# A change to a kernel

A Trainium2 kernel in raw Bass. Each change is traced through the code before it is run; then its result is given, and at the end why.

## The inputs

From the reference program:

~~~python
kernel_name = 'mk_conv_seq_d1_conv_nchw256_r2_f9725c'
_drawn_inputs = setup_inputs
def setup_inputs(seed: int=0):
    np.random.seed(seed)
    _w = jnp.asarray
    def _rec_inputs():
        import jax
        import jax.numpy as jnp
        _gk = jax.random.key(seed)
        x = -0.0002928 + 1 * jax.random.normal(jax.random.fold_in(_gk, 1), (4, 128, 32, 32), jnp.float32)
        return x
    x = _rec_inputs()
    def _L0_conv_setup():
        import jax, jax.numpy as jnp
        import numpy as np
        DIM = 128
        GROUPS = 32
        EPS = 1e-06
        key = jax.random.key(seed)
        ks = jax.random.split(key, 7)
        B, C, H, W = (4, DIM, 32, 32)
        s = 1.0 / np.sqrt(C)
        return {'x': jax.random.normal(ks[0], (B, C, H, W), dtype=jnp.float32), 'gamma': jnp.ones((C,), dtype=jnp.float32), 'beta': jnp.zeros((C,), dtype=jnp.float32), 'w_qkv': jax.random.normal(ks[1], (3 * C, C), dtype=jnp.float32) * s, 'b_qkv': jnp.zeros((3 * C,), dtype=jnp.float32), 'w_proj': jax.random.normal(ks[2], (C, C), dtype=jnp.float32) * s, 'b_proj': jnp.zeros((C,), dtype=jnp.float32)}
    _L0_conv_all = _L0_conv_setup()
    _L0_conv_in = {k: v for k, v in _L0_conv_all.items() if k in ('gamma', 'beta', 'w_qkv', 'b_qkv', 'w_proj', 'b_proj')}
    del _L0_conv_all
    return {'x': x, 'L0_conv_gamma': _L0_conv_in['gamma'], 'L0_conv_beta': _L0_conv_in['beta'], 'L0_conv_w_qkv': _L0_conv_in['w_qkv'], 'L0_conv_b_qkv': _L0_conv_in['b_qkv'], 'L0_conv_w_proj': _L0_conv_in['w_proj'], 'L0_conv_b_proj': _L0_conv_in['b_proj']}
def setup_inputs(seed=0):
    import zlib
    import numpy as np
    out = dict(_drawn_inputs(seed))
    spreads = {'L0_conv_gamma': (1.0, 0.2),
     'L0_conv_beta': (0.0, 0.1),
     'L0_conv_b_qkv': (0.0, 0.1),
     'L0_conv_b_proj': (0.0, 0.1)}
    factors = {}
    for name, (base, spread) in spreads.items():
        noise = np.random.default_rng([zlib.crc32(name.encode()), seed]).standard_normal(out[name].shape)
        drawn = base * np.exp(spread * noise) if base else spread * noise
        out[name] = jnp.asarray(drawn.astype(out[name].dtype))
    for name, factor in factors.items():
        out[name] = (out[name] * factor).astype(out[name].dtype)
    return out
~~~

## The kernel

This version passes the check below. Parts that the changes do not touch are left out, as marked.

~~~python
from contextlib import ExitStack
import math
import concourse.bass as bass
from concourse import mybir
ALU = mybir.AluOpType
ACT = mybir.ActivationFunctionType
F32 = mybir.dt.float32
BF16 = mybir.dt.bfloat16
F16 = mybir.dt.float16
U32 = mybir.dt.uint32
AX_X = mybir.AxisListType.X
P = 128
B = 4
N = 1024
GROUP = 4
EPS = 1e-6
HALF = 512
TILES = N // P
CT = HALF // P
G = B * TILES
SLOTS = 2
RING = 4
PT_RING = 6
LAG = 4
LAST = G - 1
Z_BOUND = math.sqrt(GROUP * N)
T_MAX = 2.0
C_PER_A = P * Z_BOUND
V_MAX = 4.0
FIRST_WARM = 5
SECOND_WARM = 3
WARM_UP = 4
KEEP_WARM = 4
TINY = 1e-30
G_TINY = 1e-12
LOG2_P = 10
def attention_block(nc, x, gamma, beta, w_qkv, b_qkv, w_proj, b_proj, out):
    x_d = x.rearrange("b c h w -> b c (h w)")
    out_d = out.rearrange("b c h w -> b c (h w)")
    col = lambda v: v.rearrange("(c a) -> c a", a=1)
    with ExitStack() as ctx:
        def sb(name, shape, dt=F32):
            return ctx.enter_context(nc.sbuf_tensor(name, shape, dt))
        def pb(name, shape, dt=F32):
            return ctx.enter_context(nc.psum_tensor(name, shape, dt))
        def sem(name):
            return ctx.enter_context(nc.semaphore(name))
        x_sb = sb("x_sb", [P, B * N])
        wqkv_sb = sb("wqkv_sb", [P, 3, P])
        wp_sb = sb("wp_sb", [P, P])
        gamma_c = sb("gamma_c", [P, 1])
        beta_c = sb("beta_c", [P, 1])
# ... lines 53 to 59 left out
        bq_c = sb("bq_c", [P, 1])
        bv_c = sb("bv_c", [P, 1])
        bp_c = sb("bp_c", [P, 1])
        ident32 = sb("ident32", [P, P])
# ... lines 64 to 72 left out
        wpT = sb("wpT", [P, P])
        a_raw = sb("a_raw", [P, P])
        w_raw = sb("w_raw", [P, P])
# ... lines 76 to 89 left out
        w_lo = sb("w_lo", [P, P], F16)
        esc = sb("esc", [P, 1])
        neg_esc = sb("neg_esc", [P, 1])
        bn = sb("bn", [P, B, 2, 6])
        bn_seen = sb("bn_seen", [P, 1])
        chan_mv = sb("chan_mv", [P, B, 2])
        dev = sb("dev", [P, B])
        var_in = sb("var_in", [P, B])
        neg_mean = sb("neg_mean", [P, B])
        var_eps = sb("var_eps", [P, B])
        rstd = sb("rstd", [P, B])
        rg = sb("rg", [P, B])
        z32 = sb("z32", [P, N])
# ... lines 103 to 108 left out
        row_max = sb("row_max", [P, G])
        exp_bias = sb("exp_bias", [P, G])
# ... lines 111 to 115 left out
        ident16 = sb("ident16", [P, P], F16)
        oT_sb = sb("oT_sb", [P, 2, P])
        out_sb = sb("out_sb", [P, B * N])
        scores = pb("scores", [P, SLOTS, N])
        o_ps = pb("o_ps", [P, 2, HALF])
        misc = pb("misc", [P, 2, HALF])
        x_first = [sem("x_first0"), sem("x_first1")]
        x_rest = [sem(f"x_rest{b}") for b in range(1, B)]
        wqk_loaded = sem("wqk_loaded")
        wv_loaded = sem("wv_loaded")
        wp_loaded = sem("wp_loaded")
        gcol_loaded = sem("gcol_loaded")
# ... lines 128 to 130 left out
        gmax_safe = sem("gmax_safe")
# ... lines 132 to 136 left out
        c_loaded = sem("c_loaded")
# ... lines 138 to 142 left out
        half_ready = sem("half_ready")
        a_psum = sem("a_psum")
        c_psum = sem("c_psum")
        wpT_psum = sem("wpT_psum")
        w_psum = sem("w_psum")
# ... lines 148 to 162 left out
        amax_all = sem("amax_all")
# ... lines 164 to 167 left out
        wpT_ready = sem("wpT_ready")
        wraw_ready = sem("wraw_ready")
# ... lines 170 to 188 left out
        z_second = sem("z_second")
# ... lines 190 to 194 left out
        vlo_ready = sem("vlo_ready")
        scores_ready = sem("scores_ready")
        max_ready = sem("max_ready")
        bias_ready = sem("bias_ready")
        exp_ready = sem("exp_ready")
        phi_ready = sem("phi_ready")
        plo_ready = sem("plo_ready")
# ... lines 202 to 207 left out
        ident16_ready = sem("ident16_ready")
# ... lines 209 to 214 left out
        def stat(b, which):
            return o_ps[:, b, 3 * P + which:3 * P + which + 1] if b < 2 else misc[:, which, 0:1]
        def turned_half(g, which):
            return scores[:, g % SLOTS, which * HALF:(which + 1) * HALF].bitcast(F16)
        def z_part(b, half):
            return b * 2 + half if b else 1
        def t_part(b, half):
            return b * 2 + half + 2
        def wait(eng, s, value):
            if value > 0:
                eng.wait_ge(s, value)
        block = ctx.enter_context(nc.Block())
        @block.sync
        def _(sp):
            w_d = w_qkv.rearrange("(t o) c -> o t c", t=3)
            sp.dma_start(gamma_c[:], col(gamma)).then_inc(gcol_loaded, 16)
            sp.dma_start(x_sb[:, 0:HALF], x_d[0, :, 0:HALF]).then_inc(x_first[0], 16)
            sp.dma_start(wp_sb[:], w_proj).then_inc(wp_loaded, 16)
            sp.dma_start(wqkv_sb[:, 2], w_d[:, 2]).then_inc(wv_loaded, 16)
            sp.dma_start(bv_c[:], col(b_qkv[2 * P:3 * P])).then_inc(o_loaded, 16)
            sp.dma_start(bp_c[:], col(b_proj)).then_inc(o_loaded, 16)
            sp.wait_ge(wqk_loaded, 16)
            sp.wait_ge(x_first[0], 16)
            for b in range(1, B):
                sp.dma_start(x_sb[:, b * N:(b + 1) * N], x_d[b]).then_inc(x_rest[b - 1], 16)
            def store(first, tiles):
                b, s = divmod(first, TILES)
                sp.wait_ge(out_ready, first + tiles)
                sp.dma_start(out_d[b, :, s * P:(s + tiles) * P],
                             out_sb[:, first * P:(first + tiles) * P]).then_inc(stored, 16)
            for g in range(G):
                wait(sp, pv_ready, g - PT_RING + 1)
                if g < LAST - 1:
                    sp.wait_ge(phi_ready, g + 1)
                    sp.dma_start(ptT[:, g % PT_RING, 0], p_hl[:, g % RING, 0], transpose=True
                                 ).then_inc(hi_transposed[g % RING], 16)
                if g < LAST:
                    sp.wait_ge(plo_ready, g + 1)
                    sp.dma_start(ptT[:, g % PT_RING, 1], p_hl[:, g % RING, 1], transpose=True
                                 ).then_inc(lo_transposed[g % RING], 16)
                done = g - LAG - CT
                if done >= 0 and done % CT == 0:
                    store(done, CT)
            for first in range(G - 2 * CT, G - CT, CT):
                store(first, CT)
            store(G - CT, CT - 1)
            store(G - 1, 1)
            sp.wait_ge(stored, 16 * (G // CT + 1))
        @block.gpsimd
        def _(pool):
            pool.dma_start(bq_c[:], col(b_qkv[0:P])).then_inc(c_loaded, 16)
            nc.gpsimd.memset(zero32[:], 0.0).then_inc(zeroed, 1)
            pool.wait_ge(zeroed, 1)
            nc.gpsimd.affine_select(out=ident32[:], in_=zero32[:], compare_op=ALU.not_equal, fill=1.0, base=0,
                                    pattern=[[-1, P]], channel_multiplier=1).then_inc(consts, 1)
            pool.dma_start(beta_c[:], col(beta)).then_inc(c_loaded, 16)
            def power(b):
                pool.wait_ge(vareps_ready, b + 1)
                nc.gpsimd.tensor_tensor(rstd[:, b:b + 1], var_eps[:, b:b + 1], minus_half[:], ALU.pow
                                        ).then_inc(rstd_ready, 1)
                pool.wait_ge(rstd_ready, b + 1)
                pool.wait_ge(gs_ready, 1)
                nc.gpsimd.tensor_tensor(rg[:, b:b + 1], rstd[:, b:b + 1], gs[:], ALU.mult).then_inc(rg_ready, 1)
            def shift(b):
                pool.wait_ge(rg_ready, b + 1)
                pool.wait_ge(mean_ready, b + 1)
                nc.gpsimd.tensor_tensor(nmr[:, b:b + 1], neg_mean[:, b:b + 1], rg[:, b:b + 1], ALU.mult
                                        ).then_inc(nmr_ready, 1)
            def normalise(b, half):
                pool.wait_ge(rg_ready, b + 1)
                pool.wait_ge(zlo_ready, b * 2)
                cols = slice(half * HALF, (half + 1) * HALF)
                nc.gpsimd.tensor_scalar(z32[:, cols], x_sb[:, b * N + half * HALF:b * N + (half + 1) * HALF],
                                        neg_mean[:, b:b + 1], rg[:, b:b + 1], ALU.add, ALU.mult
                                        ).then_inc(z_ready, 1)
            def z_high(b, half):
                cols = slice(half * HALF, (half + 1) * HALF)
                pool.wait_ge(z_ready, z_part(b, half))
                nc.gpsimd.tensor_copy(z_hi[:, b * N + half * HALF:b * N + (half + 1) * HALF], z32[:, cols]
                                      ).then_inc(zhi_ready, 1)
            def z_low(b, half):
                to = slice(b * N + half * HALF, b * N + (half + 1) * HALF)
                pool.wait_ge(z_ready, z_part(b, half))
                pool.wait_ge(zhi_ready, b * 2 + half + 1)
                nc.gpsimd.tensor_tensor(z_lo[:, to], z32[:, half * HALF:(half + 1) * HALF], z_hi[:, to],
                                        ALU.subtract).then_inc(zlo_ready, 1)
            def p_low(g):
                pool.wait_ge(phi_ready, g + 1)
                wait(pool, lo_transposed[g % RING], 16 * (g // RING))
                nc.gpsimd.tensor_tensor(p_hl[:, g % RING, 1], probs[:, g % RING], p_hl[:, g % RING, 0],
                                        ALU.subtract).then_inc(plo_ready, 1)
            pool.wait_ge(ginv_ready, 1)
            nc.gpsimd.tensor_tensor(gs[:], gamma_c[:], g_inv[:], ALU.mult).then_inc(gs_ready, 1)
            nc.gpsimd.tensor_tensor(s2[:], g_max[:, 1:2], g_max[:, 1:2], ALU.mult).then_inc(s2_ready, 1)
            pool.wait_ge(s2_ready, 1)
            nc.gpsimd.tensor_scalar(esc_s[:, 0:1], s2[:], 1.0 / math.sqrt(P), None, ALU.mult).then_inc(escs_ready, 1)
            nc.gpsimd.tensor_scalar(esc_s[:, 1:2], s2[:], -1.0 / math.sqrt(P), None, ALU.mult
                                    ).then_inc(escs_ready, 1)
            pool.wait_ge(half_ready, 1)
            power(0)
            shift(0)
            nc.gpsimd.tensor_scalar(z32[:, HALF:N], x_sb[:, HALF:N], neg_mean[:, 0:1], rg[:, 0:1],
                                    ALU.add, ALU.mult).then_inc(z_second, 1)
            pool.wait_ge(wmax_ready, 1)
            nc.gpsimd.tensor_scalar(w_diag[:], ident32[:], w_max[:, 0:1], None, ALU.mult).then_inc(wdiag_ready, 1)
            pool.wait_ge(winv_ready, 1)
            pool.wait_ge(wraw_ready, 1)
            nc.gpsimd.tensor_tensor(w_out[:], w_max[:, 2:3], g_max[:, 1:2], ALU.mult).then_inc(wout_ready, 1)
            nc.gpsimd.tensor_scalar(w_n[:], w_raw[:], w_inv[:], None, ALU.mult).then_inc(wn_ready, 1)
            pool.wait_ge(wn_ready, 1)
            nc.gpsimd.tensor_copy(w_hi[:], w_n[:]).then_inc(whi_ready, 1)
            pool.wait_ge(whi_ready, 1)
            nc.gpsimd.tensor_tensor(w_lo[:], w_n[:], w_hi[:], ALU.subtract).then_inc(w_ready, 1)
            for g in range(G):
                b, s = divmod(g, TILES)
# ... lines 330 to 347 left out
                        z_low(b + 1, s // 2 - 1)
        @block.scalar
        def _(act):
            w_d = w_qkv.rearrange("(t o) c -> o t c", t=3)
            act.dma_start(x_sb[:, HALF:N], x_d[0, :, HALF:N]).then_inc(x_first[1], 16)
            act.dma_start(wqkv_sb[:, 0:2], w_d[:, 0:2]).then_inc(wqk_loaded, 16)
            def z_high(b, half):
                act.wait_ge(nmr_ready, b + 1)
                cols = slice(b * N + half * HALF, b * N + (half + 1) * HALF)
                nc.scalar.activation(z_hi[:, cols], x_sb[:, cols], ACT.Identity, bias=nmr[:, b:b + 1],
                                     scale=rg[:, b:b + 1]).then_inc(zhi_ready, 1)
            def t_high(b, half):
                act.wait_ge(t_psum, t_part(b, half))
                first = P if b == 0 and half == 0 else 0
                nc.scalar.activation(t_hi[:, b * N + half * HALF + first:b * N + (half + 1) * HALF],
                                     misc[:, half, first:HALF], ACT.Identity, bias=ct[:]).then_inc(thi_ready, 1)
            def v_high(b, half):
                act.wait_ge(v_psum, b * 2 + half + 1)
                nc.scalar.activation(v_hi[:, b * N + half * HALF:b * N + (half + 1) * HALF], misc[:, half],
                                     ACT.Copy).then_inc(vhi_ready, 1)
            def exponentials(g):
                if g == 0:
                    act.wait_ge(esc_ready, 2)
                act.wait_ge(bias_ready, g + 1)
                wait(act, plo_ready, g - RING + 1)
                nc.scalar.activation(probs[:, g % RING], scores[:, g % SLOTS], ACT.Exp, bias=exp_bias[:, g:g + 1],
                                     scale=esc[:], accum_out=row_sum[:, g:g + 1]).then_inc(exp_ready, 1)
            def p_high(g):
                act.wait_ge(exp_ready, g + 1)
                wait(act, hi_transposed[g % RING], 16 * (g // RING))
                nc.scalar.activation(p_hl[:, g % RING, 0], probs[:, g % RING], ACT.Copy).then_inc(phi_ready, 1)
            act.wait_ge(a_psum, 1)
            nc.scalar.activation(a_raw[:], scores[:, 0, 0:P], ACT.Copy).then_inc(araw_ready, 1)
            z_high(0, 0)
            z_high(0, 1)
            act.wait_ge(ainv_ready, 1)
            act.wait_ge(araw_ready, 1)
            nc.scalar.activation(a_hi[:], a_raw[:], ACT.Copy, scale=a_inv[:]).then_inc(ahi_ready, 1)
            act.wait_ge(craw_ready, 1)
            nc.scalar.activation(ct[:], c_raw[:], ACT.Copy, scale=a_inv[:]).then_inc(ct_ready, 1)
            act.wait_ge(wpT_psum, 1)
            nc.scalar.activation(wpT[:], scores[:, 1, HALF + P:HALF + 2 * P], ACT.Copy).then_inc(wpT_ready, 1)
            act.wait_ge(t_psum, 1)
            act.wait_ge(ct_ready, 1)
            nc.scalar.activation(t_hi[:, 0:P], misc[:, 1, 0:P], ACT.Identity, bias=ct[:]).then_inc(thi_ready, 1)
            t_high(0, 0)
            act.wait_ge(amax_safe, 1)
            act.wait_ge(escs_ready, 2)
            nc.scalar.activation(neg_esc[:], a_max[:, 2:3], ACT.Copy, scale=esc_s[:, 1:2]).then_inc(esc_ready, 1)
            nc.scalar.activation(esc[:], a_max[:, 2:3], ACT.Copy, scale=esc_s[:, 0:1]).then_inc(esc_ready, 1)
            act.wait_ge(w_psum, 1)
            nc.scalar.activation(w_raw[:], o_ps[:, 1, P:2 * P], ACT.Copy).then_inc(wraw_ready, 1)
            t_high(0, 1)
            for g in range(G):
                b, s = divmod(g, TILES)
# ... lines 403 to 411 left out
                if s in (6, 7) and b + 1 < B:
                    t_high(b + 1, s - 6)
            act.wait_ge(hi_turned, 2)
            act.wait_ge(pv_ready, LAST - PT_RING + 1)
            act.wait_ge(hi_moved, 1)
            nc.scalar.activation(ptT[:, LAST % PT_RING, 0].rearrange("p k q -> p (k q)"), turned_half(LAST, 0), ACT.Copy
                                 ).then_inc(hi_moved, 1)
        @block.vector
        def _(dve):
            def channel_stats(b, half):
                if b == 0:
                    dve.wait_ge(x_first[half], 16)
                else:
                    dve.wait_ge(x_rest[b - 1], 16)
                nc.vector.bn_stats(bn[:, b, half, :], x_sb[:, b * N + half * HALF:b * N + (half + 1) * HALF]
                                   ).then_inc(bn_done, 1)
                if half == (1 if b else 0):
                    dve.wait_ge(bn_done, b * 2 + 2)
                    nc.vector.tensor_copy(bn_seen[:], bn[:, b, half, 0:1])
                    nc.vector.bn_aggr(chan_mv[:, b], bn[:, b].rearrange("p a f -> p (a f)")).then_inc(chan_ready, 1)
            nc.vector.memset(minus_half[:], -0.5).then_inc(half_ready, 1)
            nc.vector.memset(ones16[:], 1.0).then_inc(const_dve, 1)
            nc.vector.memset(warm[:], 0.0).then_inc(const_warm, 1)
            nc.vector.memset(onesb[:], 1.0).then_inc(const_dve, 1)
            dve.wait_ge(consts, 1)
            nc.vector.tensor_reduce(group_sum[:], ident32[:].rearrange("p (g j) -> p g j", j=GROUP),
                                    AX_X, ALU.add).then_inc(const_dve, 1)
            dve.wait_ge(const_dve, 3)
            nc.vector.tensor_scalar(group_avg[:].rearrange("p (g j) -> p g j", j=GROUP),
                                    group_sum[:].unsqueeze(2).broadcast_to([P, P // GROUP, GROUP]),
                                    1.0 / GROUP, None, ALU.mult).then_inc(const_dve, 1)
            dve.wait_ge(gcol_loaded, 16)
            nc.vector.tensor_scalar(g_diag[:], ident32[:], gamma_c[:], None, ALU.mult).then_inc(gdiag_ready, 1)
            nc.vector.tensor_copy(ident16[:], ident32[:]).then_inc(ident16_ready, 1)
            def group_mean(b):
                dve.wait_ge(mean_psum, b + 1)
                dve.wait_ge(chan_ready, b + 1)
                nc.vector.tensor_scalar(dev[:, b:b + 1], chan_mv[:, b, 0:1], stat(b, 0), None, ALU.subtract
                                        ).then_inc(dev_ready, 1)
                nc.vector.tensor_scalar(neg_mean[:, b:b + 1], stat(b, 0), -1.0, None, ALU.mult
                                        ).then_inc(mean_ready, 1)
                dve.wait_ge(dev_ready, b + 1)
                nc.vector.tensor_scalar(var_in[:, b:b + 1], dev[:, b:b + 1], dev[:, b:b + 1], chan_mv[:, b, 1:2],
                                        ALU.mult, ALU.add).then_inc(var_ready, 1)
            def group_var(b):
                dve.wait_ge(var_psum, b + 1)
                nc.vector.tensor_scalar(var_eps[:, b:b + 1], stat(b, 1), EPS, None, ALU.add
                                        ).then_inc(vareps_ready, 1)
            def t_low(b, half):
                dve.wait_ge(thi_ready, t_part(b, half))
                first = P if b == 0 and half == 0 else 0
                cols = slice(b * N + half * HALF + first, b * N + (half + 1) * HALF)
                nc.vector.scalar_tensor_tensor(out=t_lo[:, cols], in0=misc[:, half, first:HALF], scalar=ct[:],
                                               in1=t_hi[:, cols], op0=ALU.add, op1=ALU.subtract
                                               ).then_inc(tlo_ready, 1)
            def v_low(b, half):
                dve.wait_ge(vhi_ready, b * 2 + half + 1)
                cols = slice(b * N + half * HALF, b * N + (half + 1) * HALF)
                nc.vector.tensor_tensor(v_lo[:, cols], misc[:, half], v_hi[:, cols], ALU.subtract
                                        ).then_inc(vlo_ready, 1)
            def maxima(g):
                dve.wait_ge(scores_ready, g + 1)
                nc.vector.tensor_reduce(row_max[:, g:g + 1], scores[:, g % SLOTS], AX_X, ALU.max
                                        ).then_inc(max_ready, 1)
                dve.wait_ge(max_ready, g + 1)
                if g == 0:
                    dve.wait_ge(esc_ready, 2)
                nc.vector.tensor_scalar(exp_bias[:, g:g + 1], row_max[:, g:g + 1], neg_esc[:],
                                        LOG2_P * math.log(2.0), ALU.mult, ALU.add).then_inc(bias_ready, 1)
            def inverse_sum(g):
                dve.wait_ge(exp_ready, g + 1)
                nc.vector.reciprocal(rinv[:, g:g + 1], row_sum[:, g:g + 1]).then_inc(rinv_ready, 1)
            def scale_output(g):
                dve.wait_ge(pv_ready, g + 1)
                dve.wait_ge(rinv_ready, g + 1)
                if g == 0:
                    dve.wait_ge(wout_ready, 1)
                wait(dve, turned, g - 1)
                nc.vector.tensor_scalar(oT_sb[:, g % 2], o_ps[:, g % 2, 0:P], rinv[:, g:g + 1], w_out[:],
                                        ALU.mult, ALU.mult).then_inc(oT_ready, 1)
            def add_input(g):
                dve.wait_ge(turned, g + 1)
                cols = slice(g * P, (g + 1) * P)
                nc.vector.scalar_tensor_tensor(out=out_sb[:, cols], in0=o_ps[:, g % 2, P:2 * P], scalar=bo[:],
                                               in1=x_sb[:, cols], op0=ALU.add, op1=ALU.add).then_inc(out_ready, 1)
            channel_stats(0, 1)
            channel_stats(0, 0)
            dve.wait_ge(gmax_psum, 1)
            nc.vector.tensor_reduce(g_max[:, 0:1], scores[:, 1, HALF:HALF + P], AX_X, ALU.max,
                                    apply_absolute_value=True).then_inc(gmax_all, 1)
            group_mean(0)
            dve.wait_ge(gmax_all, 1)
            nc.vector.tensor_scalar(g_max[:, 1:2], g_max[:, 0:1], G_TINY, None, ALU.max).then_inc(gmax_safe, 1)
            dve.wait_ge(gmax_safe, 1)
            nc.vector.reciprocal(g_inv[:], g_max[:, 1:2]).then_inc(ginv_ready, 1)
            dve.wait_ge(araw_ready, 1)
# ... lines 508 to 519 left out
            nc.vector.scalar_tensor_tensor(out=a_max[:, 0:1], in0=c_abs[:], scalar=1.0 / C_PER_A, in1=a_rowmax[:],
                                           op0=ALU.mult, op1=ALU.max).then_inc(amax_ready, 1)
            dve.wait_ge(amax_ready, 1)
            nc.vector.tensor_scalar(a_diag[:], ident32[:], a_max[:, 0:1], None, ALU.mult).then_inc(adiag_ready, 1)
            dve.wait_ge(rg_ready, 1)
            dve.wait_ge(mean_ready, 1)
            nc.vector.tensor_scalar(z32[:, 0:HALF], x_sb[:, 0:HALF], neg_mean[:, 0:1], rg[:, 0:1],
                                    ALU.add, ALU.mult).then_inc(z_ready, 1)
            dve.wait_ge(amax_psum, 1)
            nc.vector.tensor_reduce(a_max[:, 1:2], o_ps[:, 1, 0:P], AX_X, ALU.max).then_inc(amax_all, 1)
            dve.wait_ge(amax_all, 1)
            nc.vector.tensor_scalar(a_max[:, 2:3], a_max[:, 1:2], 1.0 / T_MAX, TINY, ALU.mult, ALU.max
                                    ).then_inc(amax_safe, 1)
# ... lines 533 to 539 left out
            nc.vector.scalar_tensor_tensor(out=a_lo[:], in0=a_raw[:], scalar=a_inv[:], in1=a_hi[:],
                                           op0=ALU.mult, op1=ALU.subtract).then_inc(a_ready, 1)
            dve.wait_ge(z_second, 1)
            dve.wait_ge(zhi_ready, 2)
            nc.vector.tensor_tensor(z_lo[:, HALF:N], z32[:, HALF:N], z_hi[:, HALF:N], ALU.subtract
                                    ).then_inc(zlo_ready, 1)
            dve.wait_ge(thi_ready, 1)
            nc.vector.scalar_tensor_tensor(out=t_lo[:, 0:P], in0=misc[:, 1, 0:P], scalar=ct[:], in1=t_hi[:, 0:P],
                                           op0=ALU.add, op1=ALU.subtract).then_inc(tlo_ready, 1)
            t_low(0, 0)
            dve.wait_ge(wraw_ready, 1)
            nc.vector.tensor_reduce(w_max[:, 0:1], w_raw[:], AX_X, ALU.max, apply_absolute_value=True
                                    ).then_inc(wmax_ready, 1)
            for g in range(G):
                b, s = divmod(g, TILES)
                done = g - LAG - 1
                if done >= 0:
                    scale_output(done)
                maxima(g)
                if done >= 0:
                    add_input(done)
                if g >= 1:
                    inverse_sum(g - 1)
                if g == 0:
                    dve.wait_ge(wmax_psum, 1)
                    nc.vector.tensor_reduce(w_max[:, 1:2], o_ps[:, 1, 2 * P:3 * P], AX_X, ALU.max).then_inc(wmax_all, 1)
                    dve.wait_ge(wmax_all, 1)
                    nc.vector.tensor_scalar(w_max[:, 2:3], w_max[:, 1:2], 1.0 / V_MAX, TINY, ALU.mult, ALU.max
                                            ).then_inc(wmax_safe, 1)
                    dve.wait_ge(wmax_safe, 1)
                    nc.vector.reciprocal(w_inv[:], w_max[:, 2:3]).then_inc(winv_ready, 1)
                if g == 1:
                    channel_stats(1, 0)
                if g == 2:
                    channel_stats(1, 1)
                    t_low(0, 1)
                    dve.wait_ge(bo_psum, 1)
                    dve.wait_ge(o_loaded, 32)
                    nc.vector.tensor_tensor(bo[:], bp_c[:], o_ps[:, 0, 0:1], ALU.add).then_inc(bo_ready, 1)
                    group_mean(1)
                    v_low(0, 0)
# ... lines 581 to 591 left out
                if s == 7 and b + 1 < B:
                    t_low(b + 1, 0)
                if s == 0 and b >= 1:
                    t_low(b, 1)
            scale_output(LAST - 4)
            dve.wait_ge(hi_turned, 1)
            dve.wait_ge(pv_ready, LAST - PT_RING)
            nc.vector.tensor_copy(ptT[:, (LAST - 1) % PT_RING, 0].rearrange("p k q -> p (k q)").bitcast(U32),
                                  turned_half(LAST - 1, 0).bitcast(U32)).then_inc(hi_moved, 1)
            add_input(LAST - 4)
            inverse_sum(LAST)
            scale_output(LAST - 3)
# ... lines 604 to 619 left out
        def _(pe):
            def group_mean(b):
                pe.wait_ge(chan_ready, b + 1)
                nc.tensor.matmul(stat(b, 0), group_avg[:], chan_mv[:, b, 0:1], start=True, stop=True
                                 ).then_inc(mean_psum, 1)
            def group_var(b):
                pe.wait_ge(var_ready, b + 1)
                nc.tensor.matmul(stat(b, 1), group_avg[:], var_in[:, b:b + 1], start=True, stop=True
                                 ).then_inc(var_psum, 1)
            def t_products(b, half):
                pe.wait_ge(zlo_ready, b * 2 + half + 1)
                if b == 0 and half == 1:
                    pe.wait_ge(tlo_ready, 1)
                first = P if b == 0 and half == 0 else 0
                cols = slice(b * N + half * HALF + first, b * N + (half + 1) * HALF)
                dst = misc[:, half, first:HALF]
                nc.tensor.matmul(dst, a_hi[:], z_hi[:, cols], start=True, stop=False)
                nc.tensor.matmul(dst, a_hi[:], z_lo[:, cols], start=False, stop=False)
                nc.tensor.matmul(dst, a_lo[:], z_hi[:, cols], start=False, stop=True).then_inc(t_psum, 1)
            def v_products(b, half):
                for k in range(CT):
                    first = b * N + (half * CT + k) * P
                    cols = slice(first, first + P)
                    dst = misc[:, half, k * P:(k + 1) * P]
                    nc.tensor.matmul(dst, z_hi[:, cols], w_hi[:], start=True, stop=False)
                    nc.tensor.matmul(dst, z_hi[:, cols], w_lo[:], start=False, stop=False)
                    last = nc.tensor.matmul(dst, z_lo[:, cols], w_hi[:], start=False, stop=True)
                last.then_inc(v_psum, 1)
            def score_tile(g):
                b, s = divmod(g, TILES)
                pe.wait_ge(tlo_ready, t_part(b, s // CT) if g else 1)
                wait(pe, exp_ready, g - SLOTS + 1)
                if s == 0:
                    pe.wait_ge(zlo_ready, b * 2 + 2 if b else 1)
                rows = slice(g * P, (g + 1) * P)
                for half in range(2):
                    if g == 0 and half == 1:
                        pe.wait_ge(zlo_ready, 2)
                    cols = slice(b * N + half * HALF, b * N + (half + 1) * HALF)
                    dst = scores[:, g % SLOTS, half * HALF:(half + 1) * HALF]
                    nc.tensor.matmul(dst, t_hi[:, rows], z_hi[:, cols], start=True, stop=False)
                    nc.tensor.matmul(dst, t_hi[:, rows], z_lo[:, cols], start=False, stop=False)
                    last = nc.tensor.matmul(dst, t_lo[:, rows], z_hi[:, cols], start=False, stop=True)
                last.then_inc(scores_ready, 1)
            def values(g):
                b = g // TILES
                if g < LAST - 1:
                    pe.wait_ge(hi_transposed[g % RING], 16 * (g // RING + 1))
                else:
                    pe.wait_ge(hi_moved, g - LAST + 2)
                wait(pe, out_ready, g - 1)
                pe.wait_ge(vlo_ready, b * 2 + 2)
                dst = o_ps[:, g % 2, 0:P]
                for k in range(TILES):
                    keys = slice(b * N + k * P, b * N + (k + 1) * P)
                    hi = ptT[:, g % PT_RING, 0, k]
                    nc.tensor.matmul(dst, hi, v_hi[:, keys], start=(k == 0), stop=False)
                    nc.tensor.matmul(dst, hi, v_lo[:, keys], start=False, stop=False)
                if g < LAST:
                    pe.wait_ge(lo_transposed[g % RING], 16 * (g // RING + 1))
                else:
                    pe.wait_ge(lo_moved, 1)
                for k in range(TILES):
                    keys = slice(b * N + k * P, b * N + (k + 1) * P)
                    last = nc.tensor.matmul(dst, ptT[:, g % PT_RING, 1, k], v_hi[:, keys], start=False,
                                            stop=(k == TILES - 1))
                last.then_inc(pv_ready, 1)
            def turn_high(g):
                pe.wait_ge(phi_ready, g + 1)
                for k in range(TILES):
                    last = nc.tensor.transpose(turned_half(g, 0)[:, k * P:(k + 1) * P],
                                               p_hl[:, g % RING, 0, k * P:(k + 1) * P], ident16[:])
                last.then_inc(hi_turned, 1)
            def turn(g):
                pe.wait_ge(oT_ready, g + 1)
                nc.tensor.transpose(o_ps[:, g % 2, P:2 * P], oT_sb[:, g % 2], ident32[:]).then_inc(turned, 1)
            def warm_up(count):
                for _ in range(count):
                    nc.tensor.matmul(scores[:, 1, 0:HALF], ones16[:], warm[:], start=True, stop=True)
# ... lines 699 to 705 left out
            warm_up(SECOND_WARM)
            pe.wait_ge(wqk_loaded, 16)
            pe.wait_ge(c_loaded, 32)
            nc.tensor.matmul(scores[:, 0, HALF:HALF + 1], wqkv_sb[:, 1], bq_c[:], start=True, stop=False)
            pe.wait_ge(const_dve, 4)
# ... lines 711 to 714 left out
            pe.wait_ge(araw_ready, 1)
            nc.tensor.matmul(scores[:, 0, HALF:HALF + 1], a_raw[:], beta_c[:], start=False, stop=True
                             ).then_inc(c_psum, 1)
            pe.wait_ge(consts, 1)
            pe.wait_ge(wp_loaded, 16)
            pe.wait_ge(gmax_all, 1)
            nc.tensor.transpose(scores[:, 1, HALF + P:HALF + 2 * P], wp_sb[:], ident32[:]).then_inc(wpT_psum, 1)
            pe.wait_ge(adiag_ready, 1)
            nc.tensor.matmul(o_ps[:, 1, 0:P], onesb[:], a_diag[:], start=True, stop=True).then_inc(amax_psum, 1)
            warm_up(WARM_UP)
            pe.wait_ge(zlo_ready, 1)
            pe.wait_ge(a_ready, 1)
            nc.tensor.matmul(misc[:, 1, 0:P], a_hi[:], z_hi[:, 0:P], start=True, stop=False)
            nc.tensor.matmul(misc[:, 1, 0:P], a_hi[:], z_lo[:, 0:P], start=False, stop=False)
            nc.tensor.matmul(misc[:, 1, 0:P], a_lo[:], z_hi[:, 0:P], start=False, stop=True).then_inc(t_psum, 1)
            t_products(0, 0)
            pe.wait_ge(wpT_ready, 1)
            pe.wait_ge(wv_loaded, 16)
            pe.wait_ge(amax_all, 1)
            nc.tensor.matmul(o_ps[:, 1, P:2 * P], wqkv_sb[:, 2], wpT[:], start=True, stop=True).then_inc(w_psum, 1)
            for g in range(G):
                b, s = divmod(g, TILES)
                score_tile(g)
# ... lines 738 to 742 left out
                if g == 1:
                    pe.wait_ge(wraw_ready, 1)
                    pe.wait_ge(o_loaded, 32)
                    nc.tensor.matmul(o_ps[:, 0, 0:1], w_raw[:], beta_c[:], start=True, stop=False)
                    nc.tensor.matmul(o_ps[:, 0, 0:1], wpT[:], bv_c[:], start=False, stop=True).then_inc(bo_psum, 1)
                if g > LAG:
                    turn(g - LAG - 1)
                if g >= LAG:
                    if g == LAG + 1:
                        pe.wait_ge(vareps_ready, 2)
                    values(g - LAG)
                if g == 2:
                    pe.wait_ge(w_ready, 1)
                    for half in range(2):
                        pe.wait_ge(tlo_ready, t_part(0, half))
# ... lines 758 to 777 left out
                if s == 7 and b + 1 < B:
                    pe.wait_ge(vareps_ready, min(b + 3, B))
                    pe.wait_ge(vlo_ready, b * 2 + 2)
                    t_products(b + 1, 1)
            pe.wait_ge(ident16_ready, 1)
            turn_high(LAST - 1)
            values(LAST - 3)
# ... lines 785 to 798 left out
_INS = ['x', 'L0_conv_gamma', 'L0_conv_beta', 'L0_conv_w_qkv', 'L0_conv_b_qkv', 'L0_conv_w_proj', 'L0_conv_b_proj']
_OUT = ((4, 128, 32, 32), 'float32')
def kernel(**inputs):
# ... lines 802 to 807 left out
    for name in _INS:
        a = _np.ascontiguousarray(inputs[name])
        arrays[f"in_{name}_dram"] = a
        args.append(nc.dram_tensor(f"in_{name}_dram", a.shape, _mybir.dt.from_np(a.dtype), kind="ExternalInput").ap())
    shape, dtype = _OUT
    out = nc.dram_tensor("out_0_dram", shape, _mybir.dt.from_np(_np.dtype(dtype)), kind="ExternalOutput").ap()
# ... lines 814 to 817 left out
~~~

## The check

Each version is built for the chip and then run in the instruction-level simulator with its race detector on. The run must end, and the outputs must be finite and agree with the reference within bounds. A version can fail by a data race, a semaphore race, a deadlock, NaN or inf, wrong values, a read of memory that it has not written, or a refusal by the build. The simulator fills memory that was never written with NaN and refuses most reads of bytes that still belong to an earlier tile.

## Change 1, to the kernel above

~~~diff
--- before.py
+++ after.py
@@ -27,9 +27,10 @@
 T_MAX = 2.0
 C_PER_A = P * Z_BOUND
 V_MAX = 4.0
-FIRST_WARM = 5
+FIRST_WARM = 6
 SECOND_WARM = 3
-WARM_UP = 4
+THIRD_WARM = 1
+WARM_UP = 2
 KEEP_WARM = 4
 TINY = 1e-30
 G_TINY = 1e-12
@@ -90,6 +91,7 @@
         w_lo = sb("w_lo", [P, P], F16)
         esc = sb("esc", [P, 1])
         neg_esc = sb("neg_esc", [P, 1])
+        bias_c = sb("bias_c", [P, 1])
         bn = sb("bn", [P, B, 2, 6])
         bn_seen = sb("bn_seen", [P, 1])
         chan_mv = sb("chan_mv", [P, B, 2])
@@ -227,14 +229,15 @@
         @block.sync
         def _(sp):
             w_d = w_qkv.rearrange("(t o) c -> o t c", t=3)
-            sp.dma_start(gamma_c[:], col(gamma)).then_inc(gcol_loaded, 16)
-            sp.dma_start(x_sb[:, 0:HALF], x_d[0, :, 0:HALF]).then_inc(x_first[0], 16)
+            for half in range(2):
+                cols = slice(half * HALF, (half + 1) * HALF)
+                sp.dma_start(x_sb[:, cols], x_d[0, :, cols]).then_inc(x_first[half], 16)
+            sp.dma_start(wqkv_sb[:, 0:2], w_d[:, 0:2]).then_inc(wqk_loaded, 16)
             sp.dma_start(wp_sb[:], w_proj).then_inc(wp_loaded, 16)
             sp.dma_start(wqkv_sb[:, 2], w_d[:, 2]).then_inc(wv_loaded, 16)
             sp.dma_start(bv_c[:], col(b_qkv[2 * P:3 * P])).then_inc(o_loaded, 16)
             sp.dma_start(bp_c[:], col(b_proj)).then_inc(o_loaded, 16)
             sp.wait_ge(wqk_loaded, 16)
-            sp.wait_ge(x_first[0], 16)
             for b in range(1, B):
                 sp.dma_start(x_sb[:, b * N:(b + 1) * N], x_d[b]).then_inc(x_rest[b - 1], 16)
             def store(first, tiles):
@@ -252,7 +255,7 @@
                     sp.wait_ge(plo_ready, g + 1)
                     sp.dma_start(ptT[:, g % PT_RING, 1], p_hl[:, g % RING, 1], transpose=True
                                  ).then_inc(lo_transposed[g % RING], 16)
-                done = g - LAG - CT
+                done = g - LAG - CT - 1
                 if done >= 0 and done % CT == 0:
                     store(done, CT)
             for first in range(G - 2 * CT, G - CT, CT):
@@ -262,12 +265,10 @@
             sp.wait_ge(stored, 16 * (G // CT + 1))
         @block.gpsimd
         def _(pool):
-            pool.dma_start(bq_c[:], col(b_qkv[0:P])).then_inc(c_loaded, 16)
             nc.gpsimd.memset(zero32[:], 0.0).then_inc(zeroed, 1)
             pool.wait_ge(zeroed, 1)
             nc.gpsimd.affine_select(out=ident32[:], in_=zero32[:], compare_op=ALU.not_equal, fill=1.0, base=0,
                                     pattern=[[-1, P]], channel_multiplier=1).then_inc(consts, 1)
-            pool.dma_start(beta_c[:], col(beta)).then_inc(c_loaded, 16)
             def power(b):
                 pool.wait_ge(vareps_ready, b + 1)
                 nc.gpsimd.tensor_tensor(rstd[:, b:b + 1], var_eps[:, b:b + 1], minus_half[:], ALU.pow
@@ -305,16 +306,17 @@
                                         ALU.subtract).then_inc(plo_ready, 1)
             pool.wait_ge(ginv_ready, 1)
             nc.gpsimd.tensor_tensor(gs[:], gamma_c[:], g_inv[:], ALU.mult).then_inc(gs_ready, 1)
+            pool.wait_ge(half_ready, 2)
+            power(0)
+            shift(0)
+            nc.gpsimd.tensor_scalar(z32[:, HALF:N], x_sb[:, HALF:N], neg_mean[:, 0:1], rg[:, 0:1],
+                                    ALU.add, ALU.mult).then_inc(z_second, 1)
+            pool.wait_ge(gmax_safe, 1)
             nc.gpsimd.tensor_tensor(s2[:], g_max[:, 1:2], g_max[:, 1:2], ALU.mult).then_inc(s2_ready, 1)
             pool.wait_ge(s2_ready, 1)
             nc.gpsimd.tensor_scalar(esc_s[:, 0:1], s2[:], 1.0 / math.sqrt(P), None, ALU.mult).then_inc(escs_ready, 1)
             nc.gpsimd.tensor_scalar(esc_s[:, 1:2], s2[:], -1.0 / math.sqrt(P), None, ALU.mult
                                     ).then_inc(escs_ready, 1)
-            pool.wait_ge(half_ready, 1)
-            power(0)
-            shift(0)
-            nc.gpsimd.tensor_scalar(z32[:, HALF:N], x_sb[:, HALF:N], neg_mean[:, 0:1], rg[:, 0:1],
-                                    ALU.add, ALU.mult).then_inc(z_second, 1)
             pool.wait_ge(wmax_ready, 1)
             nc.gpsimd.tensor_scalar(w_diag[:], ident32[:], w_max[:, 0:1], None, ALU.mult).then_inc(wdiag_ready, 1)
             pool.wait_ge(winv_ready, 1)
@@ -348,9 +350,9 @@
                         z_low(b + 1, s // 2 - 1)
         @block.scalar
         def _(act):
-            w_d = w_qkv.rearrange("(t o) c -> o t c", t=3)
-            act.dma_start(x_sb[:, HALF:N], x_d[0, :, HALF:N]).then_inc(x_first[1], 16)
-            act.dma_start(wqkv_sb[:, 0:2], w_d[:, 0:2]).then_inc(wqk_loaded, 16)
+            act.dma_start(gamma_c[:], col(gamma)).then_inc(gcol_loaded, 16)
+            act.dma_start(bq_c[:], col(b_qkv[0:P])).then_inc(c_loaded, 16)
+            act.dma_start(beta_c[:], col(beta)).then_inc(c_loaded, 16)
             def z_high(b, half):
                 act.wait_ge(nmr_ready, b + 1)
                 cols = slice(b * N + half * HALF, b * N + (half + 1) * HALF)
@@ -368,6 +370,11 @@
             def exponentials(g):
                 if g == 0:
                     act.wait_ge(esc_ready, 2)
+                    act.wait_ge(half_ready, 2)
+                if g < LAG:
+                    act.wait_ge(max_ready, g + 1)
+                    nc.scalar.activation(exp_bias[:, g:g + 1], row_max[:, g:g + 1], ACT.Identity, bias=bias_c[:],
+                                         scale=neg_esc[:]).then_inc(bias_ready, 1)
                 act.wait_ge(bias_ready, g + 1)
                 wait(act, plo_ready, g - RING + 1)
                 nc.scalar.activation(probs[:, g % RING], scores[:, g % SLOTS], ACT.Exp, bias=exp_bias[:, g:g + 1],
@@ -378,6 +385,8 @@
                 nc.scalar.activation(p_hl[:, g % RING, 0], probs[:, g % RING], ACT.Copy).then_inc(phi_ready, 1)
             act.wait_ge(a_psum, 1)
             nc.scalar.activation(a_raw[:], scores[:, 0, 0:P], ACT.Copy).then_inc(araw_ready, 1)
+            act.wait_ge(wpT_psum, 1)
+            nc.scalar.activation(wpT[:], scores[:, 1, HALF + P:HALF + 2 * P], ACT.Copy).then_inc(wpT_ready, 1)
             z_high(0, 0)
             z_high(0, 1)
             act.wait_ge(ainv_ready, 1)
@@ -385,8 +394,8 @@
             nc.scalar.activation(a_hi[:], a_raw[:], ACT.Copy, scale=a_inv[:]).then_inc(ahi_ready, 1)
             act.wait_ge(craw_ready, 1)
             nc.scalar.activation(ct[:], c_raw[:], ACT.Copy, scale=a_inv[:]).then_inc(ct_ready, 1)
-            act.wait_ge(wpT_psum, 1)
-            nc.scalar.activation(wpT[:], scores[:, 1, HALF + P:HALF + 2 * P], ACT.Copy).then_inc(wpT_ready, 1)
+            act.wait_ge(w_psum, 1)
+            nc.scalar.activation(w_raw[:], o_ps[:, 1, P:2 * P], ACT.Copy).then_inc(wraw_ready, 1)
             act.wait_ge(t_psum, 1)
             act.wait_ge(ct_ready, 1)
             nc.scalar.activation(t_hi[:, 0:P], misc[:, 1, 0:P], ACT.Identity, bias=ct[:]).then_inc(thi_ready, 1)
@@ -395,8 +404,6 @@
             act.wait_ge(escs_ready, 2)
             nc.scalar.activation(neg_esc[:], a_max[:, 2:3], ACT.Copy, scale=esc_s[:, 1:2]).then_inc(esc_ready, 1)
             nc.scalar.activation(esc[:], a_max[:, 2:3], ACT.Copy, scale=esc_s[:, 0:1]).then_inc(esc_ready, 1)
-            act.wait_ge(w_psum, 1)
-            nc.scalar.activation(w_raw[:], o_ps[:, 1, P:2 * P], ACT.Copy).then_inc(wraw_ready, 1)
             t_high(0, 1)
             for g in range(G):
                 b, s = divmod(g, TILES)
@@ -425,11 +432,12 @@
                     dve.wait_ge(x_rest[b - 1], 16)
                 nc.vector.bn_stats(bn[:, b, half, :], x_sb[:, b * N + half * HALF:b * N + (half + 1) * HALF]
                                    ).then_inc(bn_done, 1)
-                if half == (1 if b else 0):
+                if half == 1:
                     dve.wait_ge(bn_done, b * 2 + 2)
                     nc.vector.tensor_copy(bn_seen[:], bn[:, b, half, 0:1])
                     nc.vector.bn_aggr(chan_mv[:, b], bn[:, b].rearrange("p a f -> p (a f)")).then_inc(chan_ready, 1)
             nc.vector.memset(minus_half[:], -0.5).then_inc(half_ready, 1)
+            nc.vector.memset(bias_c[:], LOG2_P * math.log(2.0)).then_inc(half_ready, 1)
             nc.vector.memset(ones16[:], 1.0).then_inc(const_dve, 1)
             nc.vector.memset(warm[:], 0.0).then_inc(const_warm, 1)
             nc.vector.memset(onesb[:], 1.0).then_inc(const_dve, 1)
@@ -442,7 +450,6 @@
                                     1.0 / GROUP, None, ALU.mult).then_inc(const_dve, 1)
             dve.wait_ge(gcol_loaded, 16)
             nc.vector.tensor_scalar(g_diag[:], ident32[:], gamma_c[:], None, ALU.mult).then_inc(gdiag_ready, 1)
-            nc.vector.tensor_copy(ident16[:], ident32[:]).then_inc(ident16_ready, 1)
             def group_mean(b):
                 dve.wait_ge(mean_psum, b + 1)
                 dve.wait_ge(chan_ready, b + 1)
@@ -473,11 +480,11 @@
                 dve.wait_ge(scores_ready, g + 1)
                 nc.vector.tensor_reduce(row_max[:, g:g + 1], scores[:, g % SLOTS], AX_X, ALU.max
                                         ).then_inc(max_ready, 1)
-                dve.wait_ge(max_ready, g + 1)
-                if g == 0:
+                if g >= LAG:
+                    dve.wait_ge(max_ready, g + 1)
                     dve.wait_ge(esc_ready, 2)
-                nc.vector.tensor_scalar(exp_bias[:, g:g + 1], row_max[:, g:g + 1], neg_esc[:],
-                                        LOG2_P * math.log(2.0), ALU.mult, ALU.add).then_inc(bias_ready, 1)
+                    nc.vector.tensor_scalar(exp_bias[:, g:g + 1], row_max[:, g:g + 1], neg_esc[:],
+                                            LOG2_P * math.log(2.0), ALU.mult, ALU.add).then_inc(bias_ready, 1)
             def inverse_sum(g):
                 dve.wait_ge(exp_ready, g + 1)
                 nc.vector.reciprocal(rinv[:, g:g + 1], row_sum[:, g:g + 1]).then_inc(rinv_ready, 1)
@@ -494,8 +501,8 @@
                 cols = slice(g * P, (g + 1) * P)
                 nc.vector.scalar_tensor_tensor(out=out_sb[:, cols], in0=o_ps[:, g % 2, P:2 * P], scalar=bo[:],
                                                in1=x_sb[:, cols], op0=ALU.add, op1=ALU.add).then_inc(out_ready, 1)
+            channel_stats(0, 0)
             channel_stats(0, 1)
-            channel_stats(0, 0)
             dve.wait_ge(gmax_psum, 1)
             nc.vector.tensor_reduce(g_max[:, 0:1], scores[:, 1, HALF:HALF + P], AX_X, ALU.max,
                                     apply_absolute_value=True).then_inc(gmax_all, 1)
@@ -546,21 +553,22 @@
             dve.wait_ge(thi_ready, 1)
             nc.vector.scalar_tensor_tensor(out=t_lo[:, 0:P], in0=misc[:, 1, 0:P], scalar=ct[:], in1=t_hi[:, 0:P],
                                            op0=ALU.add, op1=ALU.subtract).then_inc(tlo_ready, 1)
-            t_low(0, 0)
             dve.wait_ge(wraw_ready, 1)
             nc.vector.tensor_reduce(w_max[:, 0:1], w_raw[:], AX_X, ALU.max, apply_absolute_value=True
                                     ).then_inc(wmax_ready, 1)
+            t_low(0, 0)
             for g in range(G):
                 b, s = divmod(g, TILES)
                 done = g - LAG - 1
                 if done >= 0:
                     scale_output(done)
+                if done >= 1:
+                    add_input(done - 1)
                 maxima(g)
-                if done >= 0:
-                    add_input(done)
                 if g >= 1:
                     inverse_sum(g - 1)
                 if g == 0:
+                    t_low(0, 1)
                     dve.wait_ge(wmax_psum, 1)
                     nc.vector.tensor_reduce(w_max[:, 1:2], o_ps[:, 1, 2 * P:3 * P], AX_X, ALU.max).then_inc(wmax_all, 1)
                     dve.wait_ge(wmax_all, 1)
@@ -570,9 +578,9 @@
                     nc.vector.reciprocal(w_inv[:], w_max[:, 2:3]).then_inc(winv_ready, 1)
                 if g == 1:
                     channel_stats(1, 0)
+                    channel_stats(1, 1)
                 if g == 2:
-                    channel_stats(1, 1)
-                    t_low(0, 1)
+                    nc.vector.tensor_copy(ident16[:], ident32[:]).then_inc(ident16_ready, 1)
                     dve.wait_ge(bo_psum, 1)
                     dve.wait_ge(o_loaded, 32)
                     nc.vector.tensor_tensor(bo[:], bp_c[:], o_ps[:, 0, 0:1], ALU.add).then_inc(bo_ready, 1)
@@ -594,6 +602,7 @@
                 if s == 0 and b >= 1:
                     t_low(b, 1)
             scale_output(LAST - 4)
+            add_input(LAST - 5)
             dve.wait_ge(hi_turned, 1)
             dve.wait_ge(pv_ready, LAST - PT_RING)
             nc.vector.tensor_copy(ptT[:, (LAST - 1) % PT_RING, 0].rearrange("p k q -> p (k q)").bitcast(U32),
@@ -719,8 +728,13 @@
             pe.wait_ge(wp_loaded, 16)
             pe.wait_ge(gmax_all, 1)
             nc.tensor.transpose(scores[:, 1, HALF + P:HALF + 2 * P], wp_sb[:], ident32[:]).then_inc(wpT_psum, 1)
+            warm_up(THIRD_WARM)
             pe.wait_ge(adiag_ready, 1)
             nc.tensor.matmul(o_ps[:, 1, 0:P], onesb[:], a_diag[:], start=True, stop=True).then_inc(amax_psum, 1)
+            pe.wait_ge(wpT_ready, 1)
+            pe.wait_ge(wv_loaded, 16)
+            pe.wait_ge(amax_all, 1)
+            nc.tensor.matmul(o_ps[:, 1, P:2 * P], wqkv_sb[:, 2], wpT[:], start=True, stop=True).then_inc(w_psum, 1)
             warm_up(WARM_UP)
             pe.wait_ge(zlo_ready, 1)
             pe.wait_ge(a_ready, 1)
@@ -728,10 +742,6 @@
             nc.tensor.matmul(misc[:, 1, 0:P], a_hi[:], z_lo[:, 0:P], start=False, stop=False)
             nc.tensor.matmul(misc[:, 1, 0:P], a_lo[:], z_hi[:, 0:P], start=False, stop=True).then_inc(t_psum, 1)
             t_products(0, 0)
-            pe.wait_ge(wpT_ready, 1)
-            pe.wait_ge(wv_loaded, 16)
-            pe.wait_ge(amax_all, 1)
-            nc.tensor.matmul(o_ps[:, 1, P:2 * P], wqkv_sb[:, 2], wpT[:], start=True, stop=True).then_inc(w_psum, 1)
             for g in range(G):
                 b, s = divmod(g, TILES)
                 score_tile(g)
@@ -745,12 +755,12 @@
                     pe.wait_ge(o_loaded, 32)
                     nc.tensor.matmul(o_ps[:, 0, 0:1], w_raw[:], beta_c[:], start=True, stop=False)
                     nc.tensor.matmul(o_ps[:, 0, 0:1], wpT[:], bv_c[:], start=False, stop=True).then_inc(bo_psum, 1)
-                if g > LAG:
-                    turn(g - LAG - 1)
                 if g >= LAG:
                     if g == LAG + 1:
                         pe.wait_ge(vareps_ready, 2)
                     values(g - LAG)
+                if g > LAG:
+                    turn(g - LAG - 1)
                 if g == 2:
                     pe.wait_ge(w_ready, 1)
                     for half in range(2):
~~~

### Trace

1. Hunks in order.
 - Warm counts change and `THIRD_WARM` appears (bank of `scores[:, 1, 0:HALF]`).
 - `bias_c` is new: 4 bytes per partition.
 - Loads of x[0]'s second half, `wqkv_sb[:, 0:2]`, gamma, bq and beta change queues; sync loses its `x_first[0]` wait.
 - The store loop lags by one more trip.
 - Pool does `power(0)`, `shift(0)` and `z_second` before the `s2`/`esc_s` work.
 - Scalar forms `exp_bias` for g < 4; vector forms it for g >= 4. Both increment `bias_ready`.
 - The `wpT` and `w_raw` copies move earlier on scalar.
 - `channel_stats(0, *)` swap order; `ident16`, `t_low(0, *)` and `channel_stats(1, 1)` move.
 - `add_input` lags `scale_output` by one; `turn` follows `values`; the `w_psum` product moves before the t products.

2. Loads. `x_first[half]` receives 16 from its own transfer, and `channel_stats(0, half)` waits for that semaphore. Both c loads add to `c_loaded`, and PE waits for the full 32. Pool reads `gamma_c` after `ginv_ready`, which vector raises after `dve.wait_ge(gcol_loaded, 16)`. Vector's aggregation now runs at half 1 after `bn_done` 2, when both halves are issued. Closed.

3. Constants. `bias_c` is written by the second `half_ready` increment. Pool and scalar both wait for 2, and both increments come from vector, so only both memsets satisfy 2. `s2` reads `g_max[:, 1:2]` after `gmax_safe`. Closed.

4. Does the moved w product clash in bank 1 of `o_ps`? Its `start=True` clears bits in that bank, where `amax` sits at 0:P. `pe.wait_ge(amax_all, 1)` puts it after the vector's read. Scalar's `w_raw` read precedes `wraw_ready`, which pool needs before `w_n`. `wmax` is a reduction of `w_raw`, gated by `wraw_ready`, and the product that writes 2P:3P must consume its `w_diag`. The issue of that product is left out (partly left out: kernel). `wpT_ready` needs only `a_psum` and `wpT_psum`, both before this PE point. Scalar's wait for `w_psum` needs `amax_all`, which vector reaches without a t product. No cycle shows. `THIRD_WARM` writes columns 0:HALF, a different 2 KiB bank from `wpT` at HALF+P.

5. `t_low(0, 1)` at vector g=0 waits `thi_ready` 3. Scalar issues `t_high(0, 1)` before its loop, so `exponentials(0)` already depended on `t_products(0, 1)`. PE's `score_tile(2)` waits `exp_ready` 1, so that product must be issued by PE trip 1. Trip 1 needs `tlo_ready` 2, and vector issues `t_low(0, 0)` before the loop. The counts remain 1, 2, 3. Its issue line is left out (partly left out: kernel), but no printed wait makes a cycle.

6. Output pipeline.
 - At g=5, vector does `scale_output(0)` on `pv_ready` 1 and no `add_input`. PE does `values(1)` with `out_ready` 0, then `turn(0)` on `oT_ready` 1.
 - At g=6, vector does `scale_output(1)`, then `add_input(0)` on `turned` 1. PE's `values(2)` waits `out_ready` 1, so bank 0 has been read before it is overwritten; `turn(1)` follows `oT_ready` 2.
 - At g=31, vector does `scale_output(26)` and `add_input(25)`; PE does `values(27)` on `out_ready` 26, then `turn(26)`.
 - In the tail, `scale_output(27)` and the new `add_input(26)` precede the `hi_turned` wait. `values(28)` needs `out_ready` 27, which that line provides. Later PE tail lines are left out (partly left out: kernel).

7. Stores. `done = g - 9` reaches 22, giving first = 0, 4, 8, 12, 16, 20: six stores. Then 24, 28 and 31 make nine, matching `16 * (G // CT + 1)` = 144. At g=9 the wait is `out_ready` 4, from `add_input(3)` at vector trip 9, before `maxima(9)`. Its inputs come from transposes sync issued on trips up to 4. Closed.

8. New activation operands: `bias=bias_c[:]` and `scale=neg_esc[:]` are fp32 [P, 1] in SBUF, which the Trainium skill's ScalarE page permits as pointer operands. `row_max` is guarded by `act.wait_ge(max_ready, g + 1)`, and `neg_esc` by `esc_ready` 2. That wait also puts the exponential's read of the score banks after vector's maximum. Closed.

9. Can a `bias_ready` wait be met by the wrong increment? Scalar contributes 1 to 4; vector starts with g=4. For g=0, 1 and 2 the thresholds are 1, 2 and 3. Vector's g=4 increment needs `scores_ready` 5, and `score_tile(4)` has `wait(pe, exp_ready, g - SLOTS + 1)`, which is 3. So the exponential for g=2 is finished before vector can contribute, and those three waits are safe.

10. For g=3, scalar issues the activation writing `exp_bias[:, 3:4]`, then waits `bias_ready` 4. Three increments have landed. After `exp_ready` 3, PE may run `score_tile(4)` and vector `maxima(4)`: `max_ready` 5, then `esc_ready` 2 (already met), then its `bias_ready` increment. That chain asks for exponential 2, not the g=3 bias. So 3 from scalar plus 1 from vector also makes 4 while scalar's fourth write is in flight. The exponential would then read `exp_bias[:, 3:4]` too early.

11. Does another printed line hold vector back? `inverse_sum(3)` waits `exp_ready` 4, but at trip 4 it stands after `maxima(4)`. `inverse_sum(2)` at trip 3 asks only for exponential 2. `max_ready` 4 orders vector's earlier maximum before scalar, which is the opposite direction. PE's `values(0)`, which needs the transposes, comes after `score_tile(4)` in trip 4. `t_low` and `group_mean(1)` are complete by trip 2. Scalar's program order does not restrain PE or vector.

12. A `v_low(0, 1)` at vector trip 3 could supply an edge if its `v_high(0, 1)` follows the exponential for g=3. Both call sites are left out (partly left out: kernel), so that edge cannot be relied on. In time scalar would usually win, since PE must make six products and vector reduce 1024 columns first; that is not an ordering.

13. For g=4 and later the threshold exceeds scalar's four contributions, vector's increments are in its own order, and its second one needs `score_tile(5)`, which waits `exp_ready` 4 and so comes after scalar's fourth, so 5 needs all of scalar's and vector's first. Only threshold 4 is exposed.

14. Weighing: loads, banks, output rotation and store counts close. The remaining fault is `bias_ready` 4 with two unordered contributors, a semaphore race that also exposes `exp_bias[:, 3:4]`. It is possible rather than certain, because unprinted v lines could order it. The forecast is a semaphore-race report, with values likely right if it were ignored.

Verdict before the run: it fails with a semaphore race (chance of passing: 42 in 100).

### Result

The version failed with a semaphore race.

~~~text
SemaphoreRace: DVE (I-796) increments semaphore 179:bias_ready from 4 to 5 and is not ordered after Activation (I-475)'s wait for it >= 4, which can be met by Activation (I-473) (incremented it to 4) and also by this update: on hardware the wait may pass after either.
~~~

## Trying a fix

Step 10 found this: I-473 is scalar's fourth `bias_ready` increment, I-475's wait is its threshold 4, and I-796 is vector's first increment, at g = `LAG`. Vector must start counting only after scalar's four; waiting for them at that handover keeps the split of work.

~~~diff
--- before.py
+++ after.py
@@ -482,4 +482,6 @@
                                         ).then_inc(max_ready, 1)
                 if g >= LAG:
+                    if g == LAG:
+                        dve.wait_ge(bias_ready, LAG)
                     dve.wait_ge(max_ready, g + 1)
                     dve.wait_ge(esc_ready, 2)
~~~

Vector's first increment now follows all four increments that scalar's threshold 4 counts, so it cannot stand in for one; later ones follow in vector's order. The new wait could deadlock, but scalar's fourth bias needs only `max_ready` 4 from vector's maxima, and `inverse_sum(3)` already waits for `exp_ready` 4 later in that trip. The main risk is a second fault in the rotated tail or the left-out lines. Chance of passing: 86 in 100.

The patched version passed the check.

The run confirms that the wait at g = `LAG` closes the race and brings no deadlock; the patched version was not run on a chip. It cures the fault. It gives up a small overlap: vector's g=4 bias can no longer precede scalar's fourth. The cause's "Vector must start counting only after scalar's four" holds for one shared semaphore with scalar's waits as they stand here; a second semaphore in `exponentials` would also do.

## Why change 1 failed

An increment that a wait for at least a count did not count is safe when it is ordered after that wait, or after the updates that the wait counted. Vector's first update was ordered after neither. Before the change these lines were protected by vector being the only incrementer of `bias_ready`.

A chip could be harmed if vector's update landed first: the exponential could read `exp_bias[:, 3:4]` with its write in flight. The Trainium skill's VectorE page measures such stale same-engine reads, including a ScalarE accumulator output used as the next `scale` operand. That order was not run.

The trace in hindsight. The forecast was right: a semaphore race, given as likelier than a pass. Step 10 decided it, step 9 correctly cleared thresholds 1 to 3, and step 13 correctly left only threshold 4.

Step 12 rested on left-out `v_low` and `v_high` call sites; the message settles that doubt, as no edge orders vector's update after the wait. Steps 4, 5 and 6 also touched left-out lines. The patched version keeps the change's loop order and its moved w product, and it passed, so no second fault shows there.

To carry over. When a change splits the increments of one semaphore between two engines, test each threshold near the handover: ask whether the second engine's first update is ordered after that wait, or after the updates that the wait counts. If it is ordered after neither, and the wait can be met by it in place of an update that the wait counts, add one of these orders, for example by making the second engine wait for the first one's full count before its first update, or give each engine its own semaphore.
